# A change to a kernel

A Trainium2 kernel in raw Bass. Each change is traced through the code before it is run; then its result is given, and at the end why.

## The inputs

From the reference program:

~~~python
kernel_name = 'mk_conv_seq_d2_conv_nchw96_r2_2b335a'
~~~

The reference program's inputs, by name, type and shape:

~~~text
x: float32 [8, 48, 112, 112]
L0_conv_norm1_g: float32 [48]
L0_conv_norm1_b: float32 [48]
L0_conv_qkv_w: float32 [48, 144]
L0_conv_qkv_b: float32 [144]
L0_conv_proj_w: float32 [48, 48]
L0_conv_proj_b: float32 [48]
L0_conv_rel_bias_table: float32 [169, 3]
L0_conv_norm2_g: float32 [48]
L0_conv_norm2_b: float32 [48]
L0_conv_fc1_w: float32 [48, 192]
L0_conv_fc1_b: float32 [192]
L0_conv_fc2_w: float32 [192, 48]
L0_conv_fc2_b: float32 [48]
L1_conv_dw_w: float32 [48, 1, 7, 7]
L1_conv_dw_b: float32 [48]
L1_conv_ln_g: float32 [48]
L1_conv_ln_b: float32 [48]
L1_conv_w1: float32 [192, 48]
L1_conv_b1: float32 [192]
L1_conv_grn_g: float32 [192]
L1_conv_grn_b: float32 [192]
L1_conv_w2: float32 [48, 192]
L1_conv_b2: float32 [48]
~~~

## The kernel

This version passes the check below. Parts that the changes do not touch are left out, as marked.

~~~python
from contextlib import ExitStack
import concourse.bass as bass
from concourse import mybir
F32 = mybir.dt.float32
BF16 = mybir.dt.bfloat16
ALU = mybir.AluOpType
ACT = mybir.ActivationFunctionType
AX_X = mybir.AxisListType.X
C = 48
HID = 192
IMG = 112
WS = 7
TOK = WS * WS
HEADS = 3
DH = C // HEADS
SHIFT = WS // 2
PLANE = IMG * IMG
STRIP = WS * IMG
WINS = IMG // WS
STRIPS = IMG // WS // 2
HALF = STRIP // 2
QUADS = 4
QP = WINS // QUADS
HQ = HEADS * TOK
ROWB = 64
ONE = C
R = ROWB + C + 1
# ... lines 28 to 31 left out
PAD = IMG + 2 * SHIFT
# ... lines 33 to 38 left out
BANKS = {"var": (0, 1), ("u", 0): (2, 0), "proj": (1, 2), ("u", 1): (0, 1), ("u", 2): (2, 0), "cen": (2, 0),
         ("f1", 0): (1, 2), ("f1", 1): (0, 1), ("f1", 2): (2, 0), "f2": (1, 2)}
def columns(*widths):
    table, at = {}, 0
    for name, width in widths:
        table[name] = slice(at, at + width)
# ... lines 45 to 53 stand in the diff
    ("w2", 2 * F1), ("rows", HID), ("norm", 2), ("grn_g", 2), ("grn_b", 2), ("b2", 1))
def wait(eng, sem, value):
    if not isinstance(value, int) or value > 0:
        eng.wait_ge(sem, value)
class Strip:
# ... lines 59 to 68 left out
    def slot(self, ring):
        return self.raw % ring
    def turn(self, ring):
        return (4 // ring) * self.i + self.raw // ring
def attention_phase(nc, x_in, x_tokens, pack_a, x2_dram, rows_dram, rs_dram, strips, later):
    with ExitStack() as ctx:
        def sb(name, shape, dt=F32):
# ... lines 76 to 82 stand in the diff
        TPR = 2 * STRIP // ROWS_T
        ps_s = ctx.enter_context(nc.psum_tensor("ps_s", [128, 2, 512], F32))
        ps_t = ctx.enter_context(nc.psum_tensor("ps_t", [128, 2, 512], F32))
        ps_m = [ctx.enter_context(nc.psum_tensor(f"ps_m{p}", [128, 512], F32)) for p in range(3)]
        ps_o = ctx.enter_context(nc.psum_tensor("ps_o", [128, 512], F32))
        ps_out = ps_o[0:2 * C, 0:W]
        ps_den = ps_o[0:2 * C, W:2 * W]
        pack = sb("pack", [128, WIDE_A])
        def packed(name, rows):
            return pack[0:rows, PACK_A[name]]
        center = packed("center", R)
        sums_f = packed("sums", R).rearrange("p (a c) -> p a c", a=2)
        sum_w = later["sum_w"]
        eye_c = packed("eye_c", C).rearrange("p (a c) -> p a c", a=2)
        last_row = packed("last_row", 1)
        const_f = packed("picks", R)
        const_b = sb("const_b", [R, 2 * R + TOK], BF16)
# ... lines 100 to 107 stand in the diff
        norms = packed("norms", C)
# ... lines 109 to 118 stand in the diff
        centred_b = sb("centred_b", [R, 1])
        w2_own = packed("w2_own", F1)
        w2_part = packed("w2_part", 2 * F2)
        bias_f = packed("bias", R).rearrange("p (a n) -> p a n", a=2)
        bias = sb("bias", [R, 2, HQ], BF16)
        bias_l = sb("bias_l", [R, HQ], BF16)
        eps = packed("eps0", R)
# ... lines 126 to 136 left out
        XR = sb("XR", [R, 2, STRIP])
        xh0 = sb("xh0", [R, HRING, STRIP])
        xl0 = sb("xl0", [R, HRING, STRIP], BF16)
        swap = sb("swap", [R, 2, HALF])
        swap_l = sb("swap_l", [R, 2, HALF], BF16)
        Uf = sb("Uf", [R, 2, UV, STRIP])
        Ul = sb("Ul", [R, 2, UV, STRIP], BF16)
# ... lines 144 to 153 stand in the diff
        sq = sb("sq", [R, STRIP])
        sql = sb("sql", [R, STRIP], BF16)
        rs = sb("rs", [R, STRIP])
        xh1 = sb("xh1", [R, STRIP])
        xhl1 = sb("xhl1", [R, STRIP], BF16)
        G = sb("G", [128, GRING, 3, STRIP])
        x2 = sb("x2", [ROWB + C, 2, WS, PAD])
        margin = sb("margin", [C, strips // STRIPS * PAD])
        blank = sb("blank", [ROWB + C, SHIFT])
# ... lines 163 to 173 left out
        U = (Uf[:].bitcast(BF16).rearrange("p r h (n t) -> p r h n t", t=2)[:, :, :, :, 1], Ul)
# ... lines 175 to 182 left out
        values_spread = sem("values_spread")
# ... lines 184 to 188 left out
        rs_stored = [sem(f"rs_stored{r}") for r in range(2)]
        rs_loaded = [sem(f"rs_loaded{r}") for r in range(2)]
        x2_stored = [sem(f"x2_stored{r}") for r in range(2)]
        swapped = [sem(f"swapped{r}") for r in range(2)]
        x2_wrapped = sem("x2_wrapped")
# ... lines 194 to 203 stand in the diff
            return slice(HALF * b, HALF * b + HALF)
# ... lines 205 to 211 stand in the diff
        x2_strips = x2_dram.rearrange("b c (g s i w) -> b s g c i w", g=2, s=STRIPS, i=WS)
        block = ctx.enter_context(nc.Block())
        @block.sync
        def _(sp):
            def tokens_load(s):
# ... lines 217 to 239 left out
            def residual_load(s):
                if s.real:
                    wait(sp, S["x1_made"], 2 * (s.n - 1))
# ... lines 243 to 245 left out
            def swap_halves(s):
                if s.real:
                    r = s.slot(2)
                    wait(sp, S["st"], 4 * (s.n - 1))
                    wait(sp, S["lo0"], s.n + 1)
                    for src, dst in ((xh0, swap), (xl0, swap_l)):
                        for g in range(2):
                            lo, to = ROWB * g, ROWB * (1 - g)
                            sp.dma_start(dst[to:to + C + 1, r, :], src[lo:lo + C + 1, s.slot(HRING), HALF:]).then_inc(swapped[r], 16)
# ... lines 255 to 299 left out
                    margin_rows(raw - STRIPS - 2)
            for r in range(2):
                sp.wait_ge(x2_stored[r], 16 * STORES * (N // 2))
            sp.wait_ge(margins_stored, 16 * len(edges))
# ... lines 304 to 310 stand in the diff
                    wait(pool, S["t_mean"], s.n + 1)
                    wait(pool, S["t_sqr"], s.n)
                    mean = t_mean[:].unsqueeze(2).to_broadcast([ROWS_T, TPR, C])
                    nc.gpsimd.tensor_tensor(t_cen[:].rearrange("p (t c) -> p t c", c=C),
                                            XT[:, s.slot(2), :].rearrange("p (t c) -> p t c", c=C), mean, ALU.subtract
# ... lines 316 to 322 left out
            def low1(s):
                if s.real:
                    wait(pool, S["xh1"], s.n + 1)
                    wait(pool, S["f1"], 3 * s.n)
                    nc.gpsimd.tensor_tensor(xhl1[:], xh1[:], xm1[0], ALU.subtract).then_inc(S["lo1"], 1)
            def make_shift(s, j):
                if s.real:
                    q = 4 * s.n + j
                    wait(pool, S["mx"], q + 1)
                    wait(pool, S["st"], q - 1)
                    m = qmax[:, j % 2, :].unsqueeze(2).to_broadcast([R, QP * HEADS, TOK])
                    e = minus_eye.unsqueeze(1).to_broadcast([R, QP * HEADS, TOK])
                    nc.gpsimd.tensor_tensor(shift[:, j % 2], e, m, ALU.mult).then_inc(S["md"], 1)
            def wrap_columns(s):
                if s.real:
                    wait(pool, S["x2_made"], 2 * s.n + 2)
# ... lines 339 to 341 left out
                    nc.gpsimd.tensor_tensor(tile[:, :, SHIFT:2 * SHIFT], over, zero, ALU.add).then_inc(x2_margin, 1)
                    wait(pool, x2_margin, s.n + 1)
                    nc.gpsimd.tensor_tensor(over, zero, zero, ALU.add).then_inc(x2_wrapped, 1)
            def squares_low(s):
                if s.real:
                    wait(pool, S["var"], 2 * s.n)
                    wait(pool, S["sq"], s.n + 1)
                    nc.gpsimd.tensor_tensor(sql[:], sq[:], sqm[0], ALU.subtract).then_inc(S["sq_lo"], 1)
            def x1_low(s):
                if s.real:
                    wait(pool, S["cen"], 2 * s.n)
                    wait(pool, S["x1_made"], 2 * s.n + 2)
                    r = s.slot(2)
                    nc.gpsimd.tensor_tensor(xl1[:], x1[:, r, :], x1m[0][:, r, :], ALU.subtract).then_inc(S["x1_lo"], 1)
# ... lines 356 to 363 left out
                centre_tokens(s.at(4))
                make_shift(nxt, 0)
                squares_low(prv)
                low0(nx2)
# ... lines 368 to 375 stand in the diff
        def _(dve):
            chain = [0]
            def link(ins):
                chain[0] += 1
                ins.then_inc(setup_v, 1)
                return chain[0]
            def token_sums(s):
                if s.real:
# ... lines 384 to 389 left out
                    nc.vector.tensor_scalar(t_mean[:], t_sum[:], 1.0 / C, None, ALU.mult).then_inc(S["t_mean"], 1)
# ... lines 391 to 396 left out
            def normalise0(s):
                if s.real:
# ... lines 399 to 401 left out
                    wait(dve, S["st"], 4 * (s.n - 2))
                    nc.vector.tensor_tensor(xh0[:, s.slot(HRING), :], X[:, r, :], RS[:, r, :], ALU.mult).then_inc(S["xh0"], 1)
# ... lines 404 to 409 left out
            def query_max(s, j):
                if s.real:
                    q = 4 * s.n + j
                    wait(dve, S["s_q"], q + 1)
                    wait(dve, S["md"], q - 1)
                    nc.vector.tensor_reduce(
# ... lines 416 to 438 stand in the diff
                    wait(dve, S["xh1"], s.n)
                    for b in range(2):
                        wait(dve, S["cen"], 2 * s.n + b + 1)
                        nc.vector.scalar_tensor_tensor(
                            out=xc[:, cols_of(b)], in0=bank("cen", b)[0:R, 0:HALF], scalar=-1.0 / C,
                            in1=x1[:, s.slot(2), cols_of(b)], op0=ALU.mult, op1=ALU.add).then_inc(S["xc"], 1)
            def normalise1(s):
                if s.real:
                    wait(dve, S["rs"], s.n + 1)
                    wait(dve, S["f1"], 3 * s.n)
                    nc.vector.scalar_tensor_tensor(out=xh1[:], in0=xc[:], scalar=centred_b[:, 0:1], in1=rs[:],
                                                   op0=ALU.add, op1=ALU.mult).then_inc(S["xh1"], 1)
            def second_residual(s):
                if s.real:
                    wait(dve, x2_stored[s.slot(2)], 16 * STORES * s.turn(2))
                    wait(dve, S["f2"], s.n + 1)
                    n = ROWB + C
                    for b in range(2):
                        win = slice(WINS // 2 * b, WINS // 2 * b + WINS // 2)
                        out = x2[:, s.slot(2), :, 2 * SHIFT:].rearrange("p i (w j) -> p w i j", j=WS)[:, win]
                        nc.vector.tensor_tensor(
                            out, bank("f2", b)[0:n, 0:HALF].rearrange("p (w i j) -> p w i j", i=WS, j=WS),
                            x1[0:n, s.slot(2), :].rearrange("p (w i j) -> p w i j", i=WS, j=WS)[:, win],
                            ALU.add).then_inc(S["x2_made"], 1)
            def step(s):
                old, prv, nxt, nx2 = s.at(-2), s.at(-1), s.at(1), s.at(2)
# ... lines 465 to 484 stand in the diff
                    nc.vector.memset(t[:, r, :], 1.0).then_inc(x_cleared, 1)
            clear_inputs((X, RS), 0)
            for t in (ps_t, ps_s, *ps_m):
                link(nc.vector.memset(t[:], 0.0))
            assert chain[0] == CLEAN_V
            step(Strip(0, -4, N))
            clear_inputs((XR,), 0)
# ... lines 492 to 509 left out
            def split(pair_, view, src):
                k = link(nc.vector.tensor_copy(view(pair_[0]), src))
                dve.wait_ge(setup_v, k)
                link(nc.vector.tensor_tensor(view(pair_[1]), src, view(pair_[0]), ALU.subtract))
            dve.wait_ge(setup_t, 2)
            link(nc.vector.tensor_scalar(centred_b[:], ps_m[0][0:R, 0:1], -1.0, None, ALU.mult))
            link(nc.vector.tensor_tensor(out_b[:], proj_b[:], fc2_b[:], ALU.add))
            for g in range(2):
                lo = ROWB * g
                split(gram, lambda t: t[lo:lo + C + 1, :, lo:lo + C + 1],
                      ps_s[lo:lo + C + 1, 0, 0:HEADS * (C + 1)].rearrange("p (h c) -> p h c", h=HEADS))
            assert chain[0] == GRAM_V
# ... lines 522 to 531 stand in the diff
                split(w1_own, lambda t: t[lo:lo + C + 1, :], ps_s[lo:lo + C + 1, 1, C:C + F1])
                split(w1_part, lambda t: t[lo:lo + C + 1, :], ps_s[lo:lo + C + 1, 1, C + F1:C + HID])
            assert chain[0] == SETUP_V
            def split_taps(part):
                taps, rest, piece = (later[name] for name in ("taps", "rest", "piece"))
                if part == 0:
                    dve.wait_ge(later["loaded"], 16 * len(later["loads"]))
                    nc.vector.tensor_copy(piece[0][:], taps[:]).then_inc(later["split"], 1)
                elif part == 1:
                    dve.wait_ge(later["split"], 1)
                    nc.vector.tensor_tensor(rest[:], taps[:], piece[0][:], ALU.subtract).then_inc(later["split"], 1)
                else:
                    dve.wait_ge(later["split"], 2)
                    nc.vector.tensor_copy(piece[1][:], rest[:]).then_inc(later["split"], 1)
# ... lines 546 to 550 left out
        def _(act):
# ... lines 552 to 567 left out
            def square(s):
                if s.real:
                    wait(act, S["var"], 2 * s.n)
                    wait(act, S["xc"], 2 * s.n + 2)
                    nc.scalar.activation(sq[:], xc[:], ACT.Square, bias=centred_b[:, 0:1]).then_inc(S["sq"], 1)
            def log_variance(s, b):
                if s.real:
                    wait(act, S["var"], 2 * s.n + b + 1)
                    wait(act, S["xh1"], s.n)
                    nc.scalar.activation(rs[:, cols_of(b)], bank("var", b)[0:R, 0:HALF], ACT.Ln, scale=1.0 / C,
                                         bias=eps[:, 0:1]).then_inc(S["ln"], 1)
            def root(s):
                if s.real:
                    wait(act, S["ln"], 2 * s.n + 2)
                    nc.scalar.activation(rs[:], rs[:], ACT.Exp, scale=-0.5).then_inc(S["rs"], 1)
            def u_high(s, h, b):
                if s.real:
                    wait(act, S["st"], 4 * (s.n - 1))
                    wait(act, S["uu"], 6 * s.n + 2 * h + b + 1)
                    nc.scalar.copy(Uf[:, s.slot(2), h, cols_of(b)], bank(("u", h), b)[0:R, 0:HALF]).then_inc(S["u_hi"], 1)
            def exp_scores(s, j):
                if s.real:
                    q = 4 * s.n + j
                    wait(act, S["st"], q + 1)
                    wait(act, S["pv"], q - 1)
                    nc.scalar.activation(P[:, j % 2].rearrange("p (b n) h t -> p b n (h t)", b=2),
                                         ps_t[0:R, :, 0:2 * SV].rearrange("p b (n c) -> p b n c", c=SV)[:, :, :, 0:HQ],
                                         ACT.Exp).then_inc(S["ex"], 1)
            def keep_values(s, j):
                if s.real:
# ... lines 598 to 606 stand in the diff
                    wait(act, S["pv"], q + 1)
                    nc.scalar.activation(lden[:], ps_den, ACT.Ln).then_inc(S["lnd"], 1)
            def invert_sums_end(s, j):
                if s.real:
                    q = 4 * s.n + j
                    wait(act, S["lnd"], q + 1)
                    wait(act, S["nrm"], q - 1)
                    nc.scalar.activation(rden[:, j % 2, :], lden[:], ACT.Exp, scale=-1.0).then_inc(S["rdn"], 1)
            def gelu(s, k, b):
                if s.real:
                    wait(act, S["f2"], s.n - GRING + 1)
                    r = s.raw % GRING
                    wait(act, S["f1"], 3 * s.n + k + 1)
                    out = G[:, r, 2, cols_of(b)] if k == 0 else G[:, r, b, cols_of(k - 1)]
                    nc.scalar.activation(out, bank(("f1", k), b)[:, 0:HALF], ACT.Gelu).then_inc(S["ge"], 1)
# ... lines 622 to 660 left out
                    nc.scalar.preload_act_table_set("natural_log_exp_and_others")
                exp_scores(s, 3)
            act.wait_ge(eps_made, 1)
            nc.scalar.preload_act_table_set("natural_log_exp_and_others")
            for raw in range(-3, -1):
# ... lines 666 to 677 stand in the diff
            mm = nc.tensor.matmul
            last = [None, None, None]
            def free_m(use, b):
                if last[BANKS[use][b]] is not None:
                    wait(pe, *last[BANKS[use][b]])
            def taken(use, b, emptied, value):
                last[BANKS[use][b]] = (emptied, value)
            pe.wait_ge(setup_v, AUG_V)
            for k in range(2 * HEADS):
                out = ps_t[0:DH, 0, (C + 1) * k:(C + 1) * (k + 1)]
                mm(out, qkv_w[:, DH * k:DH * k + DH], aug[:, 0, :], start=True, stop=False)
                ins = mm(out, rows[0:1, DH * k:DH * k + DH], last_row[:], start=False, stop=True)
            ins.then_inc(setup_t, 1)
            pe.wait_ge(setup_v, QK_V)
            mm(ps_m[0][0:R, 0:1], center[:], fc2_b[:], start=True, stop=True)
            for g in range(2):
# ... lines 694 to 702 left out
                ins = mm(out, last_row[:], rows[0:1, 3 * C:], start=False, stop=True)
            ins.then_inc(setup_t, 1)
            pe.wait_ge(setup_v, GRAM_V)
            def channel_sums(kind, parts, done, s, emptied):
                for b in range(2):
                    free_m(done, b)
                    for m in range(2):
                        ins = mm(bank(done, b)[0:R, 0:HALF], sum_w[:, kind, :], parts[m][:, cols_of(b)],
                                 start=(m == 0), stop=(m == 1))
                    ins.then_inc(S[done], 1)
                    taken(done, b, emptied, 2 * s.n + b + 1)
            def centre(s):
                if s.real:
                    wait(pe, S["x1_lo"], s.n + 1)
                    channel_sums(0, (x1m[0][:, s.slot(2), :], xl1), "cen", s, S["xc"])
            def variance(s):
                if s.real:
                    wait(pe, S["sq_lo"], s.n + 1)
                    channel_sums(1, sqm, "var", s, S["ln"])
            def u_product(s, h):
                if s.real:
# ... lines 724 to 727 left out
                    for k, (w, m) in enumerate(((0, 0), (0, 1), (1, 0))):
                        for b in range(2):
                            for g in range(2):
                                lo, to = ROWB * g, ROWB * (g ^ b)
                                ins = mm(bank(("u", h), b)[to:to + C + 1, 0:HALF], gram[w][lo:lo + C + 1, h, lo:lo + C + 1],
                                         xm0[m][lo:lo + C + 1, r, cols_of(b)], start=(k == 0), stop=(k == 2))
                            if k == 2:
                                ins.then_inc(S["uu"], 1)
                    for b in range(2):
                        taken(("u", h), b, S["u_hi"], 6 * s.n + 2 * h + b + 1)
            def query_bias(s, j):
                if s.real:
                    if j == 0:
                        if s.n == 0:
                            wait(pe, setup_v, SETUP_V)
# ... lines 743 to 746 left out
                    for b in range(2):
                        for g in range(2):
                            lo, to = ROWB * g, ROWB * (g ^ b)
                            mm(ps_s[to:to + TOK, b, 0:2 * HQ], pick[lo:lo + TOK, 0:TOK],
                               bias[lo:lo + TOK, 0, :].unsqueeze(1).to_broadcast([TOK, 2, HQ]), start=True, stop=False)
            def query_scores(s, j):
                if s.real:
                    r = s.slot(2)
                    for k in range(2):
                        for h in range(HEADS):
                            for b in range(2):
# ... lines 758 to 764 stand in the diff
                    ins.then_inc(S["s_q"], 1)
            def keys_and_values(s, j):
                if s.real:
                    q = 4 * s.n + j
                    if s.n == 0 and j == 0:
                        wait(pe, values_low, 2)
                    if j == 0:
                        wait(pe, S["u_lo"], 3 * s.n + 3)
                    if j == QUADS // 2:
# ... lines 774 to 786 stand in the diff
                lo = ROWB * half
                return ps_t[lo:lo + TOK, b, 0:2 * SV].rearrange("p (n c) -> p n c", c=SV)[:, :, 0:HQ]
            def key_bias(s, j):
                if s.real:
                    for part in (bias[:, 1, :], bias_l[:]):
                        for b in range(2):
                            for g in range(2):
                                lo = ROWB * g
                                ins = mm(onto_scores(b, g ^ b), pick[lo:lo + TOK, 0:TOK],
                                         part[lo:lo + TOK].unsqueeze(1).to_broadcast([TOK, 2, HQ]), start=False, stop=False)
                    ins.then_inc(S["kb"], 1)
            def shift_scores(s, j):
                if s.real:
                    q = 4 * s.n + j
                    wait(pe, S["md"], q + 1)
                    for b in range(2):
                        if b == 1:
                            wait(pe, S["kb"], q + 1)
                        m = shift[:, j % 2, 2 * HEADS * b:2 * HEADS * (b + 1), :].rearrange("p (n h) t -> p n (h t)", n=2)
                        for g in range(2):
                            lo = ROWB * g
                            ins = mm(onto_scores(b, g), group_ones[lo:lo + TOK, lo:lo + TOK], m[lo:lo + TOK],
                                     start=False, stop=True)
                    ins.then_inc(S["st"], 1)
            def weigh(s, j):
                if s.real:
# ... lines 813 to 838 stand in the diff
                        wait(pe, S["lo1"], s.n + 1)
                    for b in range(2):
                        free_m(("f1", k), b)
                    for n, (w, m) in enumerate(((0, 0), (0, 1), (1, 0))):
                        for b in range(2):
                            for g in range(2) if k == 0 else (b,):
                                lo = ROWB * g
                                if k == 0:
                                    to = ROWB * (g ^ b)
# ... lines 848 to 852 left out
                                ins = mm(out, weights, xm1[m][lo:lo + C + 1, cols], start=(n == 0), stop=(n == 2))
                    ins.then_inc(S["f1"], 1)
                    for b in range(2):
                        taken(("f1", k), b, S["ge"], 6 * s.n + 2 * k + b + 1)
            def fc2(s):
                if s.real:
                    wait(pe, S["ge"], 6 * s.n + 6)
# ... lines 860 to 867 left out
                    for b in range(2):
                        for g in range(2):
                            lo, to = F2 * g, ROWB * (g ^ b)
                            ins = mm(bank("f2", b)[to:to + ROWB, 0:HALF], w2_part[lo:lo + F2, :],
                                     G[lo:lo + F2, r, 2, cols_of(b)], start=False, stop=True)
                    ins.then_inc(S["f2"], 1)
# ... lines 874 to 919 left out
SIDE = 64
# ... lines 921 to 929 left out
def convolution_phase(nc, weights, later, rows_dram, y_dram, rs_dram, images):
    with ExitStack() as ctx:
        def sb(name, shape, dt=F32):
            return ctx.enter_context(nc.sbuf_tensor(name, shape, dt))
        def sem(name):
            return ctx.enter_context(nc.semaphore(name))
        PER = 2
# ... lines 937 to 950 left out
        sq = sb("conv_sq", [128, 2, 2, half * IMG])
        sum_y = sb("sum_y", [128, 2, half * IMG])
        sum_sq = sb("sum_sq", [128, 2, half * IMG])
        rs = sb("conv_rs", [128, 2, half * IMG])
        bias = sb("conv_bias", [128, C])
# ... lines 956 to 989 left out
        def _(sp):
# ... lines 991 to 998 left out
            for k in range(2):
                lo, part = SIDE * k, rs_dram[half * k:half * (k + 1)].rearrange("b h w -> h b w")
                for r in range(2):
                    sp.dma_start(part[BLOCK * r:BLOCK * r + BLOCK],
                                 rs[lo:lo + BLOCK, r].rearrange("o (b w) -> o b w", w=IMG)).then_inc(rs_stored, 16)
# ... lines 1004 to 1023 left out
        def _(dve):
            dve.wait_ge(later["loaded"], 16 * len(later["loads"]))
            nc.vector.memset(eps[:], EPS1).then_inc(bias_made, 1)
            nc.vector.tensor_reduce(bias_sum[:], dw_b[:], AX_X, ALU.add).then_inc(bias_made, 1)
            dve.wait_ge(bias_made, 2)
            nc.vector.tensor_scalar(bias_sum[:], bias_sum[:], 1.0 / C, None, ALU.mult).then_inc(bias_made, 1)
            dve.wait_ge(bias_made, 3)
            nc.vector.tensor_scalar(bias[:], dw_b[:], bias_sum[:, 0:1], None, ALU.subtract).then_inc(bias_made, 1)
# ... lines 1032 to 1034 left out
            def low(c, s, turn):
                wait(dve, xin_loaded[s], 32 * (turn + 1))
                wait(dve, convolved, c - RING + 1)
                nc.vector.tensor_tensor(x_low[:, s], xin[:, s], x_high[:, s], ALU.subtract).then_inc(low_made, 1)
            def add(c, s):
                wait(dve, y_made, c + 1)
                wait(dve, y_added, c)
                nc.vector.tensor_tensor(sum_y[:], sum_y[:], y[:, s], ALU.add).then_inc(y_added, 1)
                wait(dve, sq_made, c + 1)
                wait(dve, sq_added, c)
                nc.vector.tensor_tensor(sum_sq[:], sum_sq[:], sq[:, s % 2], ALU.add).then_inc(sq_added, 1)
# ... lines 1046 to 1101 left out
        def _(pe):
            mm = nc.tensor.matmul
            pe.wait_ge(later["split"], 3)
            for f in range(FILLS):
                wait(pe, band_high, f - 1)
                wait(pe, band_low, f - 1)
                for o in range(PER):
                    for w, filled in enumerate((high_filled, low_filled)):
                        lo = 32 * w
                        for side in range(2):
                            ins = mm(fill_ps(w, f)[SIDE * side:SIDE * side + SIDE, o], hot[lo:lo + WS, PER * f + o, :],
# ... lines 1113 to 1117 left out
            def convolve(c, s, turn):
# ... lines 1119 to 1122 left out
                for t in range(WS):
                    for n, (w, part) in enumerate(parts):
                        for side in range(2):
                            lo = SIDE * side
                            for k in range(2):
                                ins = mm(ps[s][SIDE * k:SIDE * k + SIDE, side, 0:half * IMG],
# ... lines 1129 to 1136 left out
def response_weights(nc, sb, pack_r):
    pack = sb("pack_r", [128, WIDE_R])
    def packed(name, rows):
        return pack[0:rows, PACK_R[name]]
    center = packed("center", C)
    sum_w = sb("sum_w", [R, 2, R], BF16)
    last_row = packed("last_row", 1)
# ... lines 1144 to 1157 left out
    out_b = sb("r_out_b", [ROWB + C, 1])
# ... lines 1159 to 1162 left out
def response_phase(nc, weights, later, x2_dram, y_dram, rs_dram, out_dram, strips):
    with ExitStack() as ctx:
        def sb(name, shape, dt=F32):
            return ctx.enter_context(nc.sbuf_tensor(name, shape, dt))
        def sem(name):
            return ctx.enter_context(nc.semaphore(name))
# ... lines 1169 to 1179 left out
        ps_o = ctx.enter_context(nc.psum_tensor("r_ps_o", [128, 2, 512], F32))
# ... lines 1181 to 1203 left out
        S = sems("cleared y_cleared setup_v setup_t f1 f2 pairs mean_ps xh summed summed_act totals "
                 "gx_made mean_made inv_made scaled w2_scaled out_made ge lo")
# ... lines 1206 to 1213 left out
        SETUP_V = 16
        def halves(ap):
            return ap.rearrange("p (b n) -> p b n", b=2)
# ... lines 1217 to 1258 left out
        def _(dve):
            chain = [0]
            def link(ins):
                chain[0] += 1
                ins.then_inc(S["setup_v"], 1)
                return chain[0]
# ... lines 1265 to 1295 left out
                    nc.vector.tensor_tensor(x_low[:, r, :], xh[:, r, :], x_high[:, r, :], ALU.subtract).then_inc(S["lo"], 1)
# ... lines 1297 to 1312 left out
            def respond(s):
                if s.real and s.raw % STRIPS == 0:
# ... lines 1315 to 1320 left out
                    nc.vector.scalar_tensor_tensor(out=scale[:], in0=gx[:], scalar=inv[:, 0:1], in1=grn_g[:],
                                                   op0=ALU.mult, op1=ALU.mult).then_inc(S["scaled"], 1)
                    wait(dve, S["scaled"], 2 * img + 1)
                    nc.vector.tensor_scalar(scale[:], scale[:], 1.0, None, ALU.add).then_inc(S["scaled"], 1)
# ... lines 1325 to 1329 left out
            def finish(s):
                if s.real:
# ... lines 1332 to 1334 left out
                    wait(dve, S["f2"], s.n + 1)
                    nc.vector.scalar_tensor_tensor(
                        out=halves(OUT[:, s.slot(ORING), :]), in0=out_banks(s)[0:n, :, 0:HALF], scalar=out_b[:, 0:1],
                        in1=halves(X2[:, s.slot(XRING), :]), op0=ALU.add, op1=ALU.add).then_inc(S["out_made"], 1)
# ... lines 1339 to 1347 left out
        def _(act):
            act.wait_ge(S["cleared"], CLEARS)
            act.wait_ge(S["y_cleared"], 3)
            def sum_squares(s):
                if s.real:
                    wait(act, S["ge"], 3 * s.n + 2)
# ... lines 1354 to 1357 left out
            def features(s, t):
                if s.real:
                    slot = s.raw % RING
                    if t == 0:
                        wait(act, S["f2"], s.n - RING + 1)
                        wait(act, S["summed"], s.n - RING + 1)
                    wait(act, S["f1"], 3 * s.n + t + 1)
                    out = G[:, slot, 0:2, HALF * t:HALF * t + HALF] if t < 2 else halves(G[:, slot, 2, :])
                    nc.scalar.activation(out, ps_f[t][:, :, 0:HALF], ACT.Gelu).then_inc(S["ge"], 1)
            def norms_root(s):
                if s.real and s.raw % STRIPS == 0:
# ... lines 1369 to 1372 left out
                    nc.scalar.activation(gx[:], ps_m[:, 0, HALF:HALF + 2], ACT.Sqrt).then_inc(S["gx_made"], 1)
# ... lines 1374 to 1389 left out
        def _(pe):
            mm = nc.tensor.matmul
# ... lines 1392 to 1397 left out
            for g in range(2):
# ... lines 1399 to 1404 left out
                ins = mm(out, last_row[:], rows[:], start=False, stop=True)
            ins.then_inc(S["setup_t"], 1)
            pe.wait_ge(S["setup_v"], SETUP_V)
            def fc1(s, t):
                if s.real:
                    if t == 0:
                        wait(pe, S["lo"], s.n + 1)
                    wait(pe, S["ge"], 3 * (s.n - 1) + t + 1)
# ... lines 1413 to 1416 left out
                    for k, (w, m) in enumerate(((0, 0), (0, 1), (1, 0))):
                        for b in range(2):
                            for half in (b,) if t < 2 else range(2):
# ... lines 1420 to 1427 left out
                                ins = mm(out, weights, xm[m][lo:lo + C + 1, r, cols], start=(k == 0), stop=(k == 2))
                    ins.then_inc(S["f1"], 1)
            def pair_sums(s):
                if s.real and s.raw % STRIPS == 0:
                    img = s.raw // STRIPS
                    wait(pe, S["totals"], img + 1)
                    wait(pe, S["ge"], 3 * (s.n + STRIPS))
# ... lines 1435 to 1437 left out
            def mean_of_norms(s):
                if s.real and s.raw % STRIPS == 0:
                    img = s.raw // STRIPS
                    wait(pe, S["gx_made"], img + 1)
                    wait(pe, S["ge"], 3 * min(s.n + STRIPS + 1, N))
# ... lines 1443 to 1445 left out
            def fc2(s):
                if s.real:
# ... lines 1448 to 1454 left out
                    elif turn < len(late):
                        wait(pe, S["ge"], 3 * N)
# ... lines 1457 to 1465 left out
                    for b in range(2):
                        cols = slice(HALF * b, HALF * b + HALF)
                        for half in range(2):
                            lo, at = F2 * half, ROWB * (half ^ b)
                            ins = mm(out[at:at + ROWB, b, 0:HALF], w2s_both[lo:lo + F2, p, :],
                                     G[lo:lo + F2, slot, 2, cols], start=False, stop=True)
                    ins.then_inc(S["f2"], 1)
# ... lines 1473 to 1481 left out
def constants():
# ... lines 1483 to 1485 left out
    center = np.zeros((R, R), f)
    for g in range(2):
        lo = ROWB * g
# ... lines 1489 to 1494 left out
        lo = ROWB * g
# ... lines 1496 to 1501 left out
    eye_c = np.zeros((C, 2, C + 1), f)
    eye_c[:, 0, 0:C] = np.eye(C) - 1.0 / C
    eye_c[:, 1, 0:C] = np.eye(C)
    out["eye_c"] = eye_c.reshape(C, 2 * (C + 1))
    out["last_row"] = np.eye(1, C + 1, C, dtype=f)
    pick, ones, minus = np.zeros((R, R), f), np.zeros((R, R), f), np.zeros((R, TOK), f)
    for j in range(TOK):
# ... lines 1509 to 1522 stand in the diff
    out["mean_all"] = np.full((128, 128), 1.0 / HID, f)
    out["mean_top"] = np.where(p[:, None] < F2, f(1.0 / HID), f(0)) * np.ones((1, 128), f)
    one = 0x3F80
    dy = np.arange(SIDE)[None, :] - np.arange(BLOCK)[:, None]
    out["bands"] = ((dy[None] == np.arange(WS)[:, None, None]) * one).astype(np.uint16)
# ... lines 1528 to 1538 left out
def packs_of(prm0, prm1, con):
# ... lines 1540 to 1542 left out
    def put(pack, table, name, a, lo=0, at=0):
        a = np.asarray(a, np.float32)
        a = a.reshape(a.shape[0], -1)
        first = table[name].start + at
        pack[lo:lo + a.shape[0], first:first + a.shape[1]] = a
# ... lines 1548 to 1555 left out
    table = prm0["rel_bias_table"].reshape(SPAN, SPAN, HEADS)
    i, p = np.arange(WS)[:, None], np.arange(WS)[None, :]
    apart = table[(i - p)[:, None, :, None] + WS - 1, (i - p)[None, :, None, :] + WS - 1]
    by_query = apart.transpose(0, 1, 4, 2, 3).reshape(TOK, HQ)
    by_key = apart.transpose(2, 3, 4, 0, 1).reshape(TOK, HQ)
    for g in range(2):
        lo = ROWB * g
# ... lines 1563 to 1570 stand in the diff
    put(c, PACK_C, "dw_b", np.broadcast_to(prm1["dw_b"], (128, C)))
    bands = np.ascontiguousarray(con["bands"].reshape(WS, -1)).view(np.float32)
    for k in range(PIECES):
        put(c, PACK_C, "taps", prm1["dw_w"].reshape(C, WS, WS).transpose(1, 0, 2), 32 * k)
        c[32 * k:32 * k + WS, PACK_C["hot"]] = bands
    r = empty(WIDE_R)
    put(r, PACK_R, "center", con["center"][0:C, 0:C])
# ... lines 1578 to 1587 left out
        for lo in (0, F2):
# ... lines 1589 to 1592 left out
def program(nc, x_in, x_tokens, packs, out_dram, images):
# ... lines 1594 to 1598 left out
    with ExitStack() as ctx:
        def sb(name, shape, dt=F32):
            return ctx.enter_context(nc.sbuf_tensor(name, shape, dt))
        tiles, loads = response_weights(nc, sb, packs[2])
        later = {name: ctx.enter_context(nc.semaphore("later_" + name)) for name in ("loaded", "split")}
        with ExitStack() as inner:
            bands, taps = convolution_weights(
                nc, lambda name, shape, dt: inner.enter_context(nc.sbuf_tensor(name, shape, dt)),
# ... lines 1607 to 1625 left out
        return nc.dram_tensor(name, a.shape, mybir.dt.from_np(a.dtype), kind="ExternalInput").ap()
# ... lines 1627 to 1633 left out
    return np.roll(result.reshape(images, C, IMG, IMG), SHIFT, axis=2)
~~~

## The check

Each version is built for the chip and then run in the instruction-level simulator with its race detector on. The run must end, and the outputs must be finite and agree with the reference within bounds. A version can fail by a data race, a semaphore race, a deadlock, NaN or inf, wrong values, a read of memory that it has not written, or a refusal by the build. The simulator fills memory that was never written with NaN and refuses most reads of bytes that still belong to an earlier tile. The race detector takes semaphore waits and drains, with what follows from them, as order. Queue order serves between TensorE's matmuls and transposes, except in the row-tile case below; on another engine it does not order a compute instruction's write after an earlier compute instruction's read, whatever the distance. It also counts as data races, when nothing orders them, two engines on one PSUM bank and 32-partition quadrant, reads included; two matmuls from different row tiles of one tiling mode into one bank and quadrant; and two Pool instructions in which different Q7 cores both read or both write the same 16 partitions, the cores being counted from each operand's start partition. A wait on an engine's compute instruction covers its earlier compute instructions. Most reads of SBUF or PSUM bytes last written under another tensor's name are refused, padding included.

## Change 1, to the kernel above

~~~diff
--- before.py
+++ after.py
@@ -45,9 +45,9 @@
         at += width
     return table, at
 PACK_A, WIDE_A = columns(
-    ("center", R), ("picks", 2 * R + TOK), ("eye_c", 2 * (C + 1)), ("last_row", C + 1), ("key_ones", 4 * DH),
+    ("center", R), ("picks", 2 * R + TOK), ("eye_c", 2 * (C + 1)), ("last_row", C + 1), ("key_ones", 2 * DH),
     ("qkv_w", 3 * C), ("fc1_w", HID), ("w2_own", ROWB), ("sums", 2 * R), ("eps0", 1), ("rows", 3 * C + HID), ("norms", 4),
-    ("proj_b", 1), ("fc2_b", 1), ("w2_part", ROWB), ("proj_w", R), ("bias", 2 * HQ))
+    ("proj_b", 1), ("fc2_b", 1), ("w2_part", ROWB), ("proj_w", 2 * R), ("bias", 2 * HQ))
 PACK_C, WIDE_C = columns(("dw_b", C), ("taps", C * WS), ("hot", IMG // 2 * 32))
 PACK_R, WIDE_R = columns(
     ("center", C), ("last_row", C + 1), ("eye", 128), ("twins", 128), ("mean_all", 128), ("mean_top", 128), ("w1", 2 * C),
@@ -76,7 +76,7 @@
             return ctx.enter_context(nc.sbuf_tensor(name, shape, dt))
         def sem(name):
             return ctx.enter_context(nc.semaphore(name))
-        UV = HEADS + 2
+        UV = HEADS + 1
         SV = UV * TOK
         W = QP * TOK
         ROWS_T = 112
@@ -100,8 +100,7 @@
         pick = const_b[:, 0:R]
         group_ones = const_b[:, R:2 * R]
         minus_eye = const_b[:, 2 * R:2 * R + TOK]
-        key_ones = packed("key_ones", R).rearrange("p (a d) -> p a d", a=2)
-        wv_swap = sb("wv_swap", [R, 2 * TOK])
+        key_ones = packed("key_ones", R)
         qkv_w = packed("qkv_w", C)
         fc1_w = packed("fc1_w", C)
         rows = packed("rows", 1)
@@ -109,10 +108,10 @@
         aug = sb("aug", [C, 2, C + 1])
         qk_aug = sb("qk_aug", [DH, 2 * HEADS, C + 1])
         gram = [sb(f"gram_{p}", [R, HEADS, R], BF16) for p in "hl"]
-        wv = sb("wv", [R, 2 * TOK])
+        wv = sb("wv", [R, TOK])
         w1_own = [sb(f"w1_own_{p}", [R, F1], BF16) for p in "hl"]
         w1_part = [sb(f"w1_part_{p}", [R, F2], BF16) for p in "hl"]
-        proj_w = packed("proj_w", 2 * C)
+        proj_w = packed("proj_w", 2 * C).rearrange("p (a c) -> p a c", a=2)
         proj_b = packed("proj_b", R)
         fc2_b = packed("fc2_b", R)
         out_b = sb("out_b", [R, 1])
@@ -144,10 +143,10 @@
         qmax = sb("qmax", [R, 2, QP * HEADS])
         shift = sb("shift", [R, 2, QP * HEADS, TOK], BF16)
         P = sb("P", [R, 2, QP, HEADS, TOK])
-        V = sb("V", [R, 2, QP, 2 * C])
+        V = sb("V", [R, 2, QP, C, 2])
         lden = sb("lden", [2 * C, W])
         rden = sb("rden", [2 * C, 2, W])
-        O = sb("O", [2 * C, 2, STRIP])
+        O = sb("O", [2 * C, 2, 2, QUADS, 2 * TOK])
         x1 = sb("x1", [R, 2, STRIP])
         xl1 = sb("xl1", [R, STRIP], BF16)
         xc = sb("xc", [R, STRIP])
@@ -194,10 +193,17 @@
         x2_margin = sem("x2_margin")
         margins_stored = sem("margins_stored")
         names = ("t_sum t_mean t_cen t_sqr t_var t_ln t_rs xh0 lo0 uu u_hi u_lo s_q mx kb md st ex vev pv lnd rdn nrm "
-                 "proj x1_made x1_lo cen xc sq sq_lo var ln rs xh1 lo1 f1 ge f2 x2_made").split()
+                 "proj x1_made x1_lo cen xc sq sq_lo var ln rs xh1 lo1 f1 ge f2 vev1 x2_made").split()
         S = {nm: sem(f"{nm}_done") for nm in names}
         def halves(ap):
             return ap.rearrange("p (b n) -> p b n", b=2)
+        def of_kind(ap, a):
+            return ap.rearrange("p (j a t) -> p a j t", a=2, t=2 * TOK)[:, a]
+        def kept_values(p, j):
+            lo = ROWB * p
+            to = V[lo:lo + TOK, j % 2, :, :, p].rearrange("p (b k) c -> p b k c", b=2)
+            of = ps_t[lo:lo + TOK, :, 0:2 * SV].rearrange("p b (k c) -> p b k c", c=SV)[:, :, :, HQ:HQ + C]
+            return to, of
         def bank(use, b):
             return ps_m[BANKS[use][b]]
         def cols_of(b):
@@ -205,7 +211,7 @@
         N = strips
         CLEARS = 5
         STORES = 5
-        CLEAN_V, AUG_V, QK_V, GRAM_V, WV_V, SETUP_V = 5, 11, 13, 21, 25, 33
+        CLEAN_V, AUG_V, QK_V, GRAM_V, WV_V, SETUP_V = 5, 11, 13, 21, 23, 31
         def steps(step, first, last):
             for raw in range(first, last):
                 step(Strip(0, raw, N))
@@ -304,7 +310,7 @@
         @block.gpsimd
         def _(pool):
             nc.gpsimd.memset(eps_t[:], EPS0).then_inc(eps_made, 1)
-            for t in (wv, wv_swap, blank, margin, x2):
+            for t in (wv, V, blank, margin, x2):
                 nc.gpsimd.memset(t[:], 0.0).then_inc(cleared, 1)
             def centre_tokens(s):
                 if s.real:
@@ -368,8 +374,8 @@
             for raw in range(-4, -1):
                 step(Strip(0, raw, N))
             for r in range(2):
-                pool.wait_ge(values_spread, 4 * r + 4)
-                nc.gpsimd.tensor_tensor(Ul[:, r, HEADS:, :], Uf[:, r, HEADS:, :], U[0][:, r, HEADS:, :], ALU.subtract
+                pool.wait_ge(values_spread, r + 1)
+                nc.gpsimd.tensor_tensor(Ul[:, r, HEADS, :], Uf[:, r, HEADS, :], U[0][:, r, HEADS, :], ALU.subtract
                                         ).then_inc(values_low, 1)
             steps(step, -1, N + 3)
         @block.vector
@@ -416,23 +422,30 @@
                         qmax[:, j % 2, :].rearrange("p (b n) -> p b n", b=2),
                         ps_s[0:R, :, 0:2 * HQ].rearrange("p b (n t) -> p b n t", t=TOK),
                         AX_X, ALU.max).then_inc(S["mx"], 1)
+            def keep_values(s, j):
+                if s.real:
+                    q = 4 * s.n + j
+                    wait(dve, S["st"], q + 1)
+                    wait(dve, S["pv"], q - 1)
+                    nc.vector.tensor_copy(*kept_values(1, j)).then_inc(S["vev1"], 1)
             def divide(s, j):
                 if s.real:
                     q = 4 * s.n + j
                     wait(dve, S["rdn"], q + 1)
                     wait(dve, S["proj"], 2 * (s.n - 1))
-                    nc.vector.tensor_tensor(O[:, s.slot(2), W * j:W * j + W], ps_out, rden[:, j % 2, :], ALU.mult
+                    nc.vector.tensor_tensor(O[:, s.slot(2), :, j, :], halves(ps_out), halves(rden[:, j % 2, :]), ALU.mult
                                             ).then_inc(S["nrm"], 1)
             def first_residual(s):
                 if s.real:
                     r = s.slot(2)
                     wait(dve, xr_loaded[r], 32 * (s.turn(2) + 1))
                     wait(dve, S["x2_made"], 2 * (s.n - 1))
-                    for b in range(2):
-                        wait(dve, S["proj"], 2 * s.n + b + 1)
+                    for a in range(2):
+                        wait(dve, S["proj"], 2 * s.n + a + 1)
                         nc.vector.scalar_tensor_tensor(
-                            out=x1[:, r, cols_of(b)], in0=bank("proj", b)[0:R, 0:HALF], scalar=out_b[:, 0:1],
-                            in1=XR[:, r, cols_of(b)], op0=ALU.add, op1=ALU.add).then_inc(S["x1_made"], 1)
+                            out=of_kind(x1[:, r, :], a), in0=bank("proj", a)[0:R, 0:HALF].rearrange("p (j t) -> p j t", j=QUADS),
+                            scalar=out_b[:, 0:1], in1=of_kind(XR[:, r, :], a), op0=ALU.add, op1=ALU.add
+                            ).then_inc(S["x1_made"], 1)
             def subtract_mean(s):
                 if s.real:
                     wait(dve, S["sq"], s.n)
@@ -465,20 +478,24 @@
                 second_residual(s.at(-3))
                 divide(prv, 2)
                 query_max(s, 2)
+                keep_values(s, 0)
                 token_sums(s.at(4))
                 token_squares(s.at(3))
                 divide(prv, 3)
                 normalise0(nx2)
                 query_max(s, 3)
+                keep_values(s, 1)
                 first_residual(prv)
                 normalise1(old)
                 divide(s, 0)
                 u_low(nxt, 0)
+                keep_values(s, 2)
                 u_low(nxt, 1)
                 subtract_mean(prv)
                 u_low(nxt, 2)
                 query_max(nxt, 0)
                 divide(s, 1)
+                keep_values(s, 3)
                 query_max(nxt, 1)
             def clear_inputs(tiles, r):
                 for t in tiles:
@@ -522,10 +539,7 @@
             dve.wait_ge(cleared, CLEARS)
             for g in range(2):
                 lo = ROWB * g
-                src_v = ps_s[lo:lo + C + 1, 1, 0:C].rearrange("p (h d) -> p h d", h=HEADS)
-                for t, at in ((wv, g), (wv_swap, 1 - g)):
-                    link(nc.vector.tensor_copy(t[lo:lo + C + 1, 0:2 * C].rearrange("p (h g d) -> p h g d", h=HEADS, g=2)[:, :, at, :],
-                                               src_v))
+                link(nc.vector.tensor_copy(wv[lo:lo + C + 1, 0:C], ps_s[lo:lo + C + 1, 1, 0:C]))
             assert chain[0] == WV_V
             for g in range(2):
                 lo = ROWB * g
@@ -598,9 +612,7 @@
                     q = 4 * s.n + j
                     wait(act, S["st"], q + 1)
                     wait(act, S["pv"], q - 1)
-                    nc.scalar.copy(V[:, j % 2].rearrange("p (b n) c -> p b n c", b=2),
-                                   ps_t[0:R, :, 0:2 * SV].rearrange("p b (n c) -> p b n c", c=SV)[:, :, :, HQ:HQ + 2 * C]
-                                   ).then_inc(S["vev"], 1)
+                    nc.scalar.copy(*kept_values(0, j)).then_inc(S["vev"], 1)
             def invert_sums(s, j):
                 if s.real:
                     q = 4 * s.n + j
@@ -666,12 +678,8 @@
                 step(Strip(0, raw, N))
             act.wait_ge(setup_v, WV_V)
             for r in range(2):
-                for a in range(2):
-                    for n, t in enumerate((wv, wv_swap)):
-                        nc.scalar.copy(
-                            Uf[:, r, HEADS + a, cols_of(n)].rearrange("p (w t) -> p w t", t=TOK),
-                            t[:, TOK * a:TOK * a + TOK].unsqueeze(1).to_broadcast([R, WINS // 2, TOK])
-                        ).then_inc(values_spread, 1)
+                nc.scalar.copy(Uf[:, r, HEADS, :].rearrange("p (w t) -> p w t", t=TOK),
+                               wv[:].unsqueeze(1).to_broadcast([R, WINS, TOK])).then_inc(values_spread, 1)
             steps(step, -1, N + 2)
         @block.tensor
         def _(pe):
@@ -758,7 +766,7 @@
                                 for g in range(2):
                                     lo, to = ROWB * g, ROWB * (g ^ b)
                                     at = HQ * k + TOK * h
-                                    w = QP * j + 2 * b + k
+                                    w = QP * j + 2 * (b ^ j // 2) + k
                                     ins = mm(ps_s[to:to + TOK, b, at:at + TOK],
                                              U[0][lo:lo + C + 1, r, h, TOK * w:TOK * w + TOK], token_columns(0, lo, s, w),
                                              start=False, stop=(k == 1 and h == HEADS - 1))
@@ -774,13 +782,14 @@
                         wait(pe, swapped[s.slot(2)], 64 * (s.turn(2) + 1))
                     wait(pe, S["ex"], q)
                     wait(pe, S["vev"], q)
+                    wait(pe, S["vev1"], q)
                     r = s.slot(2)
                     for k in range(2):
                         for n, (ws, ms) in enumerate(((0, 0), (0, 1), (1, 0))):
                             for b in range(2):
                                 for g in range(2):
                                     lo, to = ROWB * g, ROWB * (g ^ b)
-                                    w = QP * j + 2 * b + k
+                                    w = QP * j + 2 * (b ^ j // 2) + k
                                     mm(ps_t[to:to + TOK, b, SV * k:SV * k + SV], token_columns(ws, lo, s, w),
                                        U[ms][lo:lo + C + 1, r, :, TOK * w:TOK * w + TOK], start=(k == 0 and n == 0), stop=False)
             def onto_scores(b, half):
@@ -813,26 +822,29 @@
                     q = 4 * s.n + j
                     wait(pe, S["ex"], q + 1)
                     wait(pe, S["vev"], q + 1)
+                    wait(pe, S["vev1"], q + 1)
                     wait(pe, S["nrm"], q)
                     for k in range(QP):
+                        at = TOK * (k ^ j // 2 * 2)
                         for h in range(HEADS):
                             lo = 2 * DH * h
-                            mm(ps_out[lo:lo + 2 * DH, TOK * k:TOK * k + TOK], V[:, j % 2, k, lo:lo + 2 * DH],
+                            mm(ps_out[lo:lo + 2 * DH, at:at + TOK], V[:, j % 2, k, DH * h:DH * h + DH, :],
                                P[:, j % 2, k, h, :], start=True, stop=True)
                     for b in range(2):
+                        at = 2 * TOK * (b ^ j // 2)
                         for h in range(HEADS):
                             lo = 2 * DH * h
-                            ins = mm(ps_den[lo:lo + 2 * DH, 2 * TOK * b:2 * TOK * (b + 1)], key_ones[:, b ^ j // 2, :],
+                            ins = mm(ps_den[lo:lo + 2 * DH, at:at + 2 * TOK], key_ones[:],
                                      P[:, j % 2, 2 * b:2 * b + 2, h, :], start=True, stop=True)
                     ins.then_inc(S["pv"], 1)
             def project(s):
                 if s.real:
                     wait(pe, S["nrm"], 4 * s.n + 4)
-                    for b in range(2):
-                        free_m("proj", b)
-                        mm(bank("proj", b)[0:R, 0:HALF], proj_w[:], O[:, s.slot(2), cols_of(b)],
+                    for a in range(2):
+                        free_m("proj", a)
+                        mm(bank("proj", a)[0:R, 0:HALF], proj_w[:, a, :], O[:, s.slot(2), a],
                            start=True, stop=True).then_inc(S["proj"], 1)
-                        taken("proj", b, S["x1_made"], 2 * s.n + b + 1)
+                        taken("proj", a, S["x1_made"], 2 * s.n + a + 1)
             def fc1(s, k):
                 if s.real:
                     if k == 0:
@@ -1509,14 +1521,13 @@
         for lo in (0, ROWB):
             pick[lo + j, [j, ROWB + j]] = 1
             minus[lo + j, j] = -1
-    key_ones = np.zeros((R, 2, 2 * DH), f)
+    key_ones = np.zeros((R, DH, 2), f)
     for g in range(2):
         lo = ROWB * g
         ones[lo:lo + TOK, lo:lo + TOK] = 1
-        for b in range(2):
-            key_ones[lo:lo + TOK, b, DH * (g ^ b):DH * (g ^ b) + DH] = 1
+        key_ones[lo:lo + TOK, :, g] = 1
     out["picks"] = np.concatenate([pick, ones, minus], 1)
-    out["key_ones"] = key_ones.reshape(R, 4 * DH)
+    out["key_ones"] = key_ones.reshape(R, 2 * DH)
     out["eye"] = np.eye(128, dtype=f)
     p = np.arange(128)
     out["twins"] = (p[:, None] % F2 == p[None, :] % F2).astype(f)
@@ -1563,8 +1574,9 @@
         put(a, PACK_A, "proj_b", prm0["proj_b"][:, None], lo)
         put(a, PACK_A, "fc2_b", prm0["fc2_b"][:, None], lo)
         put(a, PACK_A, "w2_part", prm0["fc2_w"][F1:HID], F2 * g)
-        for h in range(HEADS):
-            put(a, PACK_A, "proj_w", prm0["proj_w"][DH * h:DH * h + DH], 2 * DH * h + DH * g, lo)
+        for kind in range(2):
+            first = PACK_A["proj_w"].start + R * kind + ROWB * (g ^ kind)
+            a[g:2 * C:2, first:first + C] = prm0["proj_w"]
         put(a, PACK_A, "bias", by_query, lo)
         put(a, PACK_A, "bias", by_key, lo, HQ)
     c = empty(WIDE_C)
~~~

### Trace

1. Hunks in order.
   - Packs: `key_ones` becomes 2·DH = 32 columns and `proj_w` 2·R = 226.
   - `UV` goes from 5 to 4, so `SV` is 196. `wv_swap` is gone and `wv` is [113, 49].
   - `proj_w` gets a kind axis, `V` is [113, 2, 4, 48, 2], and `O` is [96, 2, 2, 4, 98].
   - New semaphore `vev1`, and helpers `of_kind` and `kept_values`. `WV_V` is 23 and `SETUP_V` 31.
   - Pool clears `V` in place of `wv_swap`. `values_spread` thresholds become r + 1.
   - DVE gains `keep_values`, with changed `divide` and `first_residual`, and four new calls in `step`.
   - The `wv` copies shrink to one per g. The ACT `keep_values` now covers rows 0:49 only, and the spread is one copy per r.
   - PE: window index `b ^ j // 2`, waits on `vev1`, new `weigh` and `project`. Host constants follow.

2. Setup counts. After `GRAM_V` = 21 the loop links one copy for each g, giving 23 = `WV_V`. Eight split links (two splits of two links, for two g) give 31 = `SETUP_V`. The counts agree with the asserts.

3. `values_spread`. ACT issues one copy for r = 0 and one for r = 1, and Pool waits for 1 and then 2. Each copy covers `WINS` · 49 = 784 = STRIP columns, so the whole of `Uf[:, r, HEADS]` is written before `Ul` is made. Column 48 of `wv` is the memset zero. `values_low` still reaches the 2 that PE waits for.

4. Is V written before it is read? The copies write parity 0 on rows 0:49 and parity 1 on rows 64:113. The other bytes come from Pool's `memset(t[:], 0.0)` under the name `V`. `dve.wait_ge(cleared, CLEARS)` with CLEARS = 5 puts DVE behind all five memsets. ACT waits `setup_v` ≥ 23, which DVE raises after that wait. Both close before step 0, so `weigh` contracts over real zeros.

5. Shapes. `kept_values` gives to = [49, 2, 2, 48] and of = [49, 2, 2, 48] from columns 147:195 of each 196-wide block. 2·SV = 392 fp32 fits in one bank. `V[:, j % 2, k, DH*h:DH*h+DH, :]` is 32 contiguous columns at output rows 0, 32, 64. `O[:, slot, a]` is 4·98 = 392 = HALF. `of_kind` views 784 as 4·2·98. All fp32; start partitions are 0, 32 and 64.

6. Does the parity arithmetic keep the values right? `u_product` puts group g of column half b at `ROWB * (g ^ b)`, and `swap_halves` puts the second half at the other 64 rows. For j ≥ 2, source row block g therefore holds group 1 − g. Bank b, half p of `ps_t` then holds group p ^ b ^ (j//2), window 4j + 2(b ^ j//2) + k. With a = b ^ j//2 the group is p ^ a.
   `weigh` stores slot k = 2b + k' at `TOK * (k ^ j // 2 * 2)`, which is pair a. For j = 3, k = 0 it goes to position 2, window 14, and bank 0 computed w = 12 + 2 + 0 = 14. `proj_w` rows g::2 go to columns `ROWB * (g ^ kind)`, which is p ^ a. The denominators use the same `at`. `token_columns` is left out; with the layout above the values agree.

7. `vev1` on PE. `keys_and_values` waits `vev1` ≥ q and `weigh` waits ≥ q + 1. DVE issues keep(s,0..3) in order, one increment each. keep(s,0) stands behind `query_max(s, 2)`, which needs `s_q` ≥ 4n + 3. PE must therefore issue `query_scores(s, 2)` ahead of `keys_and_values(s, 1)`, which waits for `vev1` ≥ 4n + 1. PE's `step` lies in omitted lines, so a cycle is neither shown nor excluded. DVE runs `query_max` two quads ahead, which fits the safe order.

8. Does `keep_values` on DVE meet ACT on `ps_t`? ACT's own copy reads rows 0:49, quadrants 0 and 1. DVE's reads rows 64:113, quadrants 2 and 3. That pair is disjoint by quadrant.
   `exp_scores(s, j)` on ACT reads `ps_t[0:R, :, 0:2 * SV]`, which is both banks and all four quadrants. Its waits are `st` ≥ q + 1 and `pv` ≥ q − 1. DVE's `keep_values` reads both banks in quadrants 2 and 3, with exactly the same waits. For q = 3: both wait for `st` ≥ 4 and `pv` ≥ 2, and both are released together. The Trainium skill's PSUM page says that ScalarE and VectorE reading one bank and quadrant at once collide, even at disjoint columns. The check counts the same pair. Formerly both readers stood on ACT, so the question did not arise.

9. Does something else on DVE order it behind the exp? Candidates ahead of keep(s,3) are `divide(s, 1)` (`rdn` ≥ 4n + 2), `u_low(nxt, 2)` on `u_hi`, `normalise1(old)` on `rs`, and `query_max(nxt, 0)` on `s_q`.
   - PE cannot give the edge. Its waits for `ex` ≥ 4n + 4, in `weigh(s, 3)` and `keys_and_values(nxt, 0)`, are completed only alongside `vev1` ≥ 4n + 4, which keep(s,3) itself supplies.
   - Pool's `make_shift` waits only on `mx` and `st`.
   - Through these DVE waits, an ACT edge needs an ACT instruction issued after `exp_scores(s, 3)`. The printed end of ACT's `step` is the table preload and then `exp_scores(s, 3)`, its last line. `invert_sums_end(s, 1)` and `u_high(nxt, 2)` would have to fall in ACT's next step to help. The middle of the step is omitted, but DVE consumes both within step s, so their natural place is before that exp.

10. The reverse edge: does the exp wait for DVE's keep of the same q? `exp_scores` never waits on `vev1`, and `pv` ≥ q − 1 covers only keeps up to q − 2. Nothing printed gives it. Reuse by the next quad is guarded: `keys_and_values` waits `ex`, `vev` and `vev1`.

11. Remaining places. `divide` reads `ps_o` after `rdn`, so it stays behind ACT's Ln read of that bank. `first_residual` for kind a waits `proj` ≥ 2n + a + 1 and writes interleaved columns. Consumers wait for both: `x1_low` needs `x1_made` ≥ 2n + 2. The `O` ring is held by `proj` ≥ 2(n − 1). Net space shrinks (`Uf`, `Ul`, `wv_swap`), so the build has room.

12. Weighing. Arithmetic, counts and initialisation hold. The unguarded pair is ACT's `exp_scores` against DVE's `keep_values` on the two `ps_t` banks, quadrants 2 and 3. At least j = 3 has no printed order in either direction. An omitted ACT order could cover some quads, and an omitted PE order could make a cycle; neither is as well supported. The forecast is a PSUM conflict reported as a data race in the first real strip.

Verdict before the run: it fails with a data race (chance of passing: 22 in 100).

### Result

The version failed with a data race.

~~~text
PsumBankConflict: PSUM bank conflict (core 0): Activation READ(ps_t) and the earlier DVE READ(ps_t) both use PSUM bank 2, partitions 64-95, and nothing orders them: the earlier instruction is DVE instruction #57 and engine Activation is only synchronized with DVE instructions through #55.
Prior Instruction I-3745 : DVE TensorCopy wait:S[st_done]>=1 out=[dt.float32@V_set+49153:[[768, 49], [2, 192]]] in=[dt.float32@ps_t_set+65683:[[1024, 49], [512, 2], [196, 2], [1, 48]]]  update:S[vev1_done]++1
Current Instruction I-8396 : ACT Activation wait:S[st_done]>=1 out=[dt.float32@P_set:[[1176, 113], [1, 588]]] in=[dt.float32@ps_t_set:[[1024, 113], [512, 2], [196, 2], [1, 147]], 0, 1, 0] func=ActivationFunctionType.Exp  update:S[ex_done]++1
~~~

## Trying a fix

Step 8 found this pair: DVE's earlier `keep_values` read (I-3745) and ACT's `exp_scores` read (I-8396) of `ps_t`, bank 2, partitions 64-95. Both wait `st` ≥ 1, so it is already quad 0. A repair needs one edge; `ex` ≥ q + 1 before DVE's copy supplies it for every quad.

~~~diff
--- before.py
+++ after.py
@@ -427,4 +427,5 @@
                     q = 4 * s.n + j
                     wait(dve, S["st"], q + 1)
+                    wait(dve, S["ex"], q + 1)
                     wait(dve, S["pv"], q - 1)
                     nc.vector.tensor_copy(*kept_values(1, j)).then_inc(S["vev1"], 1)
~~~

Each `exp_scores` raises `ex` once, so q + 1 covers the same quad's read, and PE's `vev1` waits already guard reuse by the next quad. ACT's own copy stays in quadrants 0 and 1. The new risk is a deadlock: left-out ACT work ahead of an exp might need DVE work behind that quad's copy, such as `token_squares` or `normalise1`. The printed pipeline makes that unlikely, and no count or space changes. Chance of passing: 72 in 100.

The patched version passed the check.

The pass confirms that `ex` ≥ q + 1 closes the pair and that the added wait makes no cycle, left-out lines included; the forecast's "unlikely" had rested on those lines. The patch cures the fault and keeps the split copy. It gives up the overlap of the exp with DVE's half of the copy. DVE's `st` wait is now implied by `ex`. The patched version was not run on a chip.

## Why change 1 failed

Two engines may not be on one PSUM bank and 32-partition quadrant with nothing between them, reads included and columns disjoint or not; the check says so, and so does the Trainium skill's PSUM page. Before the change both readers stood on ACT. On a chip the pair is exposed too: that page measured ScalarE-read against VectorE-read raising `PSUM_COLLISION`, mostly with wrong data. Whether these two reads overlap in time was not run.

The trace in hindsight. Step 8 decided it, and step 10 holds as well: the exp does not wait for the copy. Step 8 worked q = 3 by hand and step 12 was surest of j = 3, while the fault showed in the first quad; step 8's argument holds for every q. Step 9's look for an ACT order rested on left-out lines of ACT's `step`; for quad 0 the message settles it, since the DVE copy ran first. Step 6 relied on the unprinted `token_columns`, and the pass supports its arithmetic. Step 7 left open a cycle through `vev1`; the patched version keeps those waits, adds one more, and ran to its end, so there is none.

To carry over. When part of a PSUM evacuation moves to another engine, list every other access, read or write, by another engine to those banks and 32-partition quadrants, and look for waits that order each pair, directly or through a third engine; a common producer wait and disjoint columns give no order.
